# A change to a kernel

A Trainium2 kernel in raw Bass. Each change is traced through the code before it is run; then its result is given, and at the end why.

## The inputs

From the reference program:

~~~python
kernel_name = 'mk_flamingo_gated_d1_seqx_r4_e9f7d0'
~~~

The reference program's inputs, by name, type and shape:

~~~text
x: float32 [4, 512, 256]
ctx_1024: float32 [4, 512, 256]
mask_Bx1xSxS2_ik1: int32 [4, 1, 512, 512]
g_xattn: float32 [1]
g_ffn: float32 [1]
L0_xattn_adj: float32 [512, 512]
L0_xattn_Wq: float32 [256, 256]
L0_xattn_bq: float32 [256]
L0_xattn_Wk: float32 [256, 256]
L0_xattn_bk: float32 [256]
L0_xattn_Wv: float32 [256, 256]
L0_xattn_bv: float32 [256]
L0_xattn_Wo: float32 [256, 256]
L0_xattn_bo: float32 [256]
L0_ffn_gate_w: float32 [8, 256]
L0_ffn_w1: float32 [8, 256, 1024]
L0_ffn_b1: float32 [8, 1024]
L0_ffn_w2: float32 [8, 1024, 256]
L0_ffn_b2: float32 [8, 256]
~~~

## The kernel

This version passes the check below. Parts that the changes do not touch are left out, as marked.

~~~python
from contextlib import ExitStack
import concourse.bass as bass
from concourse import mybir
ALU = mybir.AluOpType
ACT = mybir.ActivationFunctionType
AX = mybir.AxisListType
F32 = mybir.dt.float32
BF16 = mybir.dt.bfloat16
I32 = mybir.dt.int32
ds = bass.ds
P = 128
EPS = 1e-5
SHUT = 1e28
BIG = 3e38
K_PARTS = (3, 3, 2)
PAIRS = sum(K_PARTS)
def build(nc, x, ctx_in, mask, g_xattn, g_ffn, adj, Wq, bq, Wk, bk, Wv, bv, Wo, bo,
          gate_w, w1, b1, w2, b2, out):
    B, S, E = x.shape
    X, _, DFF = w1.shape
    D = P // PAIRS
    H = E // D
    QT = S // P
    EC = E // P
    FC = DFF // P
    TOK = B * S
    NT = TOK // P
    SLOTS = NT + X - 1
    SLOTS_R = SLOTS + SLOTS % 2
    KNOWN = TOK - TOK // B
# ... lines 31 to 37 left out
    NG = H // HG
    QH = 2
    GROUPS = QH * NG
    QPG = QT // QH
    TPG = QPG * HG
    TILES = GROUPS * TPG
# ... lines 44 to 48 left out
    NS = 3
    NTB = 2
    LT = 4
# ... lines 52 to 55 left out
    FIRST_ACT = (5, PAIRS, 0, 0)
# ... lines 57 to 68 left out
    PRO = ["Wq", "Wk", "small", "next x", "next x", "next ctx", "next ctx", "next q", "next k", "next q", "next k",
           "Wv", "Wo", "gate"]
    PRE = len(PRO)
    FIRST_NEXT = PRO.index("next x")
# ... lines 73 to 75 left out
    USES = sorted([(10, "values", 0), (11, "values", 1)] + TAIL_A
                  + [(12, "next x", 0), (14, "next x", 1), (17, "next ctx", 0), (19, "next ctx", 1),
                     (21, "next q", 0), (26, "next k", 0), (30, "next q", 1), (35, "next k", 1)]
                  + [(45, "heads", 2), (46, "heads", 3), (50, "turn", 2), (52, "turn", 3), (53, "out", 2),
                     (56, "out", 3), (61, "normed", 2), (63, "gate", (2,)), (64, "normed", 3),
                     (66, "gate", (3,))], key=lambda use: use[0])
    LAST_USES = sorted([(10, "values", 0), (11, "values", 1), (13, "heads", 0), (14, "heads", 1), (16, "turn", 0),
                        (18, "turn", 1), (20, "out", 0), (22, "out", 1), (27, "normed", 0), (29, "normed", 1),
                        (31, "gate", (0, 1)), (39, "rank", 0), (45, "heads", 2), (46, "heads", 3), (48, "turn", 2),
                        (50, "turn", 3), (52, "out", 2), (54, "out", 3), (59, "normed", 2), (61, "gate", (2,)),
                        (62, "normed", 3), (64, "gate", (3,))], key=lambda use: use[0])
    NEXT_USES = [(k, w, a) for k, w, a in USES if w.startswith("next")]
    ACT_AT, VE_AT, ACT_QK_AT, VE_QK_AT = 1, 1, 2, 3
    OUT_STATS_AT = VE_AT + 1
    OUT_RSTD = ({32: 0, 36: 1, 56: 2, 59: 3}, {23: 0, 25: 1, 55: 2, 57: 3})
    ROW_STEPS = ({36: 0, 39: 1, 59: 2, 63: 3}, {25: 0, 27: 1, 57: 2, 59: 3})
    SHIFT_STEP, EXP_STEP, PICK_STEPS = (45, 33), (46, 34), ((47, 48, 49), (35, 36, 37))
    STATS_STEPS, RSTD_STEP, NORM_STEPS = (61, 62, 64, 65), 66, (67, 69, 71, 73)
    CAST_STEPS = {n + VE_QK_AT + 1: (i, w, a) for i, (n, w, a) in enumerate(USES)
                  if w in ("next q", "next k")}
# ... lines 96 to 102 stand in the diff
    WV_STEP, WO_STEP, GATE_STEP, FIRST_NORM_STEPS = 2, 4, 6, (2, 3, 4, 5)
    assert min(USES)[0] >= LAG and max(USES)[0] + 3 < LAG + TILES
    PER = len(USES)
    LAST_SHIFT = len(LAST_USES) - PER
    assert PER % 2 == 0 and len(NEXT_USES) == NEXT
    def at_step(uses, n):
        return [(i, w, a) for i, (k, w, a) in enumerate(uses) if k == n]
    def ready(b, i):
        return b * PER + (PRE + i + 1)
    def free(b, i):
        return b * (PER // 2) + (PRE + i) // 2
    def first_next(j):
        return FIRST_NEXT + j - PRE
    def setup_at(what):
        return PRO.index(what) - PRE
    with ExitStack() as st:
        def sb(name, shape, dt=F32):
            return st.enter_context(nc.sbuf_tensor(name, shape, dt))
        def sem(name):
            return st.enter_context(nc.semaphore(name))
# ... lines 123 to 145 left out
        ident = sb("ident", [P, P])
# ... lines 147 to 168 left out
        zrow = atT[0:1, 0].rearrange("p c q -> p (c q)")
# ... lines 170 to 189 left out
        empty = sb("empty", [P, TOK * X // P, 2], I32)
# ... lines 191 to 199 left out
        ones = sb("ones", [P, P], BF16)
# ... lines 201 to 215 left out
        bank = [st.enter_context(nc.psum_tensor(f"bank{i}", [P, 512], F32)) for i in range(8)]
        sc_bank, tr_bank, pv_bank, sp_bank = bank[0:NS], bank[NS:NS + NTB], bank[5], bank[6:8]
        x1_d = nc.dram_tensor("x1_d", [TOK + 1, E], F32, kind="Internal").ap()
        xn_d = nc.dram_tensor("xn_d", [TOK + 1, E], F32, kind="Internal").ap()
        slot_d = nc.dram_tensor("slot_d", [X * TOK + P, 2], I32, kind="Internal").ap()
        x_v = x.rearrange("b (t p) e -> b p t e", p=P)
        c_v = ctx_in.rearrange("b (t p) e -> b p t e", p=P)
        m_v = mask.rearrange("b o (t p) s -> b p (o t) s", p=P)
        adj_v = adj.rearrange("(t p) s -> p t s", p=P)
        xt_v = x.rearrange("b (t p) e -> (b t) p e", p=P)
        out_v = out.rearrange("b s e -> (b s) e")
        w1_v = w1.rearrange("x (k p) f -> x p k f", p=P)
        (s_small, s_gatew, s_bcast, s_x, s_ctx, s_mask, s_const, s_m, s_stat, s_mv, s_rstd,
         s_xn, s_p0, s_rest, s_p1, s_parts, s_stack, s_adjm, s_penal, s_v, s_score,
         s_xT, s_masked, s_shact, s_shpool, s_trans, s_cact, s_abs, s_pv, s_osb, s_tg, s_vinit) = [
            sem(n) for n in (
                "small", "gatew", "bcast", "x", "ctx", "mask", "const", "m", "stat", "mv",
                "rstd", "xn", "p0", "rest", "p1", "parts", "stack", "adjm", "penal", "v",
                "score", "xT", "masked", "shact", "shpool", "trans", "cact", "abs", "pv", "osb", "tg", "vinit")]
        s_wraw = [sem(f"wraw{w}") for w in range(4)]
        s_waited = [sem("waited0"), sem("waited1")]
        t_x, t_out = ([sem(f"{n}{k}") for k in range(2)] for n in ("t_xres", "t_out"))
        s_adj, s_perm = sem("adj"), sem("perm")
        s_first = [sem(f"first{g}") for g in range(NG)]
        r_fill, f_free = sem("r_fill"), sem("f_free")
        s_eps, t_eps, s_half = sem("eps"), sem("t_eps"), sem("half")
        s_md = [sem("md0"), sem("md1")]
        (t_rinv, t_attn, t_atT, t_x1, t_stat, t_mv, t_rstd, t_row, t_x2T, t_rowfree, r_dve, t_ones) = [
            sem("t_" + n) for n in (
                "rinv", "attn", "atT", "x1", "stat", "mv", "rstd", "row", "x2T", "rowfree", "r_dve", "ones")]
        (r_exp, r_sub, r_oh, r_pair, r_scat, r_free, r_ids, r_init, r_eid, r_w2,
         r_b2, r_mx, r_st, r_wt) = [sem("r_" + n) for n in (
             "exp", "sub", "oh", "pair", "scat", "free", "ids", "init", "eid",
             "w2", "b2", "mx", "st", "wt")]
        r_slots = [sem("r_slots0"), sem("r_slots1")]
        (f_xt, f_xgT, f_h, f_hT, f_y, f_tmp, f_out, f_gi, f_xi, f_si) = [
            sem("f_" + n) for n in ("xt", "xgT", "h", "hT", "y", "tmp", "out", "gi", "xi", "si")]
        e_dve, e_eid, e_slots, e_idx = (sem("e_" + n) for n in ("dve", "eid", "slots", "idx"))
        e_w1 = [sem(f"e_w1{u}") for u in range(len(ew1))]
        e_row, e_x1 = ([sem(f"e_{n}{u}") for u in range(EROWS)] for n in ("row", "x1"))
        e_sc = [sem(f"e_sc{u}") for u in range(EOUT)]
        f_w1 = [sem("f_w1_0"), sem("f_w1_1")]
        f_row = [sem("f_row0"), sem("f_row1")]
        f_x1 = [sem("f_x1_0"), sem("f_x1_1")]
        f_sc = [sem("f_sc0"), sem("f_sc1")]
        def xg_bank(u):
            return bank[0][:, u * E:(u + 1) * E]
        def h_bank(u, c):
            return bank[1 + 2 * u + c // 4][:, (c % 4) * P:(c % 4 + 1) * P]
        def y_bank(u):
# ... lines 266 to 272 stand in the diff
        FIRST = 16 * 2 * PAIRS
        STACKED = NQ * FIRST
        def place_of(h):
            m, near = divmod(h, H // EC)
            return near * EC + m
        def stack_in(eng, par, t, g, m0, m1, ranks, done):
            pairs = [(q, k) for q, n in enumerate(K_PARTS) for k in range(n)]
            for rank in ranks:
                a = pairs[rank][t]
                eng.dma_start(
                    stack[rank:P:PAIRS, par, t, g * HG * EC:(g + 1) * HG * EC].rearrange(
                        "p o (h m) s -> p (o h) m s", m=EC)[:, :, m0:m1].rearrange("p h m s -> p h (m s)"),
                    parts[g * (P // NQ):(g + 1) * (P // NQ), t, a, m0:m1].rearrange("p m s -> p (m s)")).then_inc(done, 16)
        def tile_of(n):
            g, r = divmod(n % TILES, TPG)
            qh, hg = divmod(g, NG)
            q2, j = divmod(r, HG)
            return g, qh * QPG + q2, q2, hg * HG + j, j
        @block.sync
        def _(sp):
# ... lines 293 to 300 left out
            sp.dma_start(rowsq[0:EC], bq.rearrange("(c p) -> c p", p=P)).then_inc(s_small, 16)
            sp.dma_start(rowsq[EC:2 * EC], bk.rearrange("(c p) -> c p", p=P)).then_inc(s_small, 16)
            sp.dma_start(maski[:], m_v[0]).then_inc(s_mask, 16)
            sp.dma_start(adjr[:], adj_v).then_inc(s_adj, 16)
            load_w(2)
            load_w(3)
            sp.dma_start(gate_r, gate_w).then_inc(s_gatew, 16)
            for dst, src in ((bvb[:], bv), (bob[:], bo)):
                sp.dma_start(dst, src.rearrange("(o e) -> o e", o=1).to_broadcast([P, E])).then_inc(s_bcast, 16)
            for n, g in enumerate((g_xattn, g_ffn)):
                sp.dma_start(gr[:, n:n + 1], g.rearrange("(o e) -> o e", o=1).to_broadcast([P, 1])).then_inc(s_bcast, 16)
            sp.wait_ge(s_xT, 2)
            sp.dma_start(xin[:], x_v[1]).then_inc(s_x, 16)
            sp.wait_ge(s_xT, 4)
            sp.dma_start(cin[:], c_v[1]).then_inc(s_ctx, 16)
            for m in range(EC):
                for g in range(NQ):
                    for t in range(2):
                        sp.wait_ge(s_parts, 2 * m + t + 1)
                        stack_in(sp, ds(0, 1), t, g, m, m + 1, range(FIRST_ACT[m * NQ + g] if t == 1 else 0, PAIRS),
                                 s_first[m * NQ + g])
            def load_xres(t, u):
                sp.dma_start(xres[:, u], xt_v[ds(t, 1)].rearrange("b p e -> p (b e)")).then_inc(t_x[u], 16)
            def rows_out(b, t, k):
                u = k % 2
                sp.wait_ge(t_row, b * 4 + k + 1)
                sp.dma_start(x1_d[ds((t + u) * P, P), :], rows[:, u, 0:E]).then_inc(t_out[u], 16)
                sp.dma_start(xn_d[ds((t + u) * P, P), :], rows[:, u, E:2 * E]).then_inc(t_out[u], 16)
            def next_xres(b, nxt, k):
                sp.wait_ge(t_x1, b * 4 + k + 1)
                if nxt is not None:
                    load_xres(nxt + k % 2, k % 2)
            def rows_free(b, k):
                for u in range(2):
                    sp.wait_ge(t_out[u], b * 64 + (16 * k + 32))
                    sp.wait_ge(t_x2T, b * 4 + k + u + 1)
                    sp.sem_inc(t_rowfree, 1)
            def tail_pair(b, t, k, nxt):
                for u in range(2):
                    next_xres(b, nxt, k + u)
                for u in range(2):
                    rows_out(b, t, k + u)
# ... lines 343 to 351 left out
            for b in range(B - 1):
# ... lines 353 to 363 left out
                for side in range(2):
                    sp.wait_ge(s_parts, (b + 1) * 4 + 3 + side)
                    for g in range(NQ):
                        stack_in(sp, par, side, g, 0, EC, range(PAIRS), s_stack)
# ... lines 368 to 376 left out
            sp.dma_start(b2b, b2.rearrange("(o x) e -> o (x e)", o=1).to_broadcast([P, X * E]).rearrange(
# ... lines 378 to 385 left out
            for s in range(EARLY):
                at = sp.value_load(base_i[0:1, s:s + 1], min_val=0, max_val=X * TOK)
# ... lines 388 to 397 left out
            sp.wait_ge(s_pv, B * GROUPS)
# ... lines 399 to 405 left out
            def load_slots(j, v, after=None):
                at = sp.value_load(base_i[0:1, ds(j + EARLY, 1)], min_val=0, max_val=X * TOK)
# ... lines 408 to 430 left out
        @block.gpsimd
        def _(po):
            po.memset(ident[:], 0.0).then_inc(s_const, 1)
            po.memset(ones[:], 1.0).then_inc(s_const, 1)
# ... lines 435 to 437 left out
            po.affine_select(out=ident[:], in_=ident[:], compare_op=ALU.not_equal, fill=1.0, base=0,
# ... lines 439 to 449 left out
            po.affine_select(out=ltri[:], in_=ones[:], compare_op=ALU.is_gt, fill=0.0, base=0,
# ... lines 451 to 461 left out
                n += 2
            numbers(seven[:], X, -1, X)
            numbers(region[:], X, TOK, 0)
            numbers(region0[:], X, TOK, 0)
            numbers(thr[:], NT, P, 0)
            numbers(slotn[:], SLOTS_R, 1, 0)
            po.memset(live[:, 0:1], 0.0).then_inc(s_const, 1)
            po.memset(live[:, 1:], 1.0).then_inc(s_const, 1)
            po.memset(dead[:, 0:1], 1e6).then_inc(s_const, 1)
            po.memset(dead[:, 1:], 0.0).then_inc(s_const, 1)
            po.memset(o_sb[:, :, 1, :], 1.0).then_inc(t_ones, 1)
            po.memset(logit[:], 0.0).then_inc(t_ones, 1)
            po.memset(empty[:, :, 0], TOK).then_inc(r_init, 1)
            po.memset(empty[:, :, 1], 0).then_inc(r_init, 1)
            po.memset(zrow, 0.0).then_inc(r_init, 1)
            po.wait_ge(r_init, 3)
            po.dma_start(slot_d[0:X * TOK].rearrange("(p s) a -> p s a", p=P), empty[:]).then_inc(r_fill, 16)
            po.dma_start(slot_d[X * TOK:], empty[:, 0]).then_inc(r_fill, 16)
            for d in (x1_d, xn_d):
                po.dma_start(d[TOK:TOK + 1, :], zrow).then_inc(r_fill, 16)
            def mask(b, qt):
                wait_apart(po, s_penal, b * QT + qt + 1)
                po.tensor_tensor(adjm[:, qt], adjr[:, qt], maski[:, qt].bitcast(F32), ALU.subtract
                                 ).then_inc(s_adjm, 1)
            def cast(b, i, t, m):
                wait_apart(po, s_md[i % 2], free(b, i) + 1)
                po.tensor_copy(parts[:, t, 1, m], rest[:]).then_inc(s_p1, 1)
            def split(t, m, nxt):
                po.wait_ge(s_p1, nxt * 4 + (2 * m + t + 1))
                po.tensor_tensor(parts[:, t, 2, m], rest[:], parts[:, t, 1, m], ALU.subtract).then_inc(s_parts, 1)
            po.wait_ge(s_adj, 16)
            for qt in range(QT // 2):
                mask(0, qt)
            norm(1)
            def tail_rstd(b, k):
                u = k % 2
                wait_apart(po, t_mv, b * 4 + k + 1)
                po.tensor_scalar(mv2[:, u, 1:2], mv2[:, u, 1:2], EPS, None, ALU.add).then_inc(t_eps, 1)
                po.wait_ge(t_eps, b * 4 + k + 1)
                po.tensor_tensor(rstd2[:, u:u + 1], mv2[:, u, 1:2], minus_half[:, 0:1],
# ... lines 502 to 507 left out
            def to_slots(t):
                po.indirect_dma_start(slot_d, bass.IndirectOffsetOnAxis(ap=posi[:, t:t + 1], axis=0),
                                      pair[:, t], None, bounds_check=X * TOK - 1,
                                      oob_is_err=False).then_inc(r_scat, 16)
            def slots_written(b):
                po.wait_ge(r_scat, b * (16 * QT) + 16 * QT)
                po.sem_inc(r_free, 1)
# ... lines 515 to 518 left out
            def early_normed(s):
                if s >= EROWS:
                    wait_apart(po, f_xt, s - EROWS + 1)
                po.indirect_dma_start(erow[s % EROWS][1], None, xn_d,
                                      bass.IndirectOffsetOnAxis(ap=eidx[:, s:s + 1], axis=0)
                                      ).then_inc(e_row[s % EROWS], 16)
# ... lines 525 to 530 left out
            def early_scatter(s):
                wait_apart(po, f_out, s + 1)
                po.indirect_dma_start(out_v, bass.IndirectOffsetOnAxis(ap=eidx[:, s:s + 1], axis=0),
                                      eout[:, s % EOUT], None, bounds_check=TOK - 1,
                                      oob_is_err=False).then_inc(e_sc[s % EOUT], 16)
            def step(b, n, last=False):
                if (n < TILES or not last) and n % 8 not in ACT_SHIFTS:
                    m = n % TILES % NB
                    wait_apart(po, s_masked, b * TILES + n + 1)
                    po.tensor_scalar(prob[:, m], prob[:, m], -1.0, negmax[:, m:m + 1], ALU.mult, ALU.add
                                     ).then_inc(s_shpool, 1)
                if n in OUT_RSTD[last]:
                    tail_rstd(b, OUT_RSTD[last][n])
                if n == SLOT_STEPS[last][0]:
                    pairs(b)
                if n in SLOT_STEPS[last]:
                    to_slots(SLOT_STEPS[last].index(n))
                if n == SCATTERED_STEP[last]:
                    slots_written(b)
                if n in LATE_MASK_STEPS:
                    if b > 0 and LATE_MASK_STEPS[n] == QT // 2:
                        wait_apart(po, s_masked, b * TILES)
                    mask(b, LATE_MASK_STEPS[n])
# ... lines 554 to 559 stand in the diff
                if n in CAST_STEPS:
                    i, what, m = CAST_STEPS[n]
                    cast(b, i, int(what == "next k"), m)
                if n in SPLIT_STEPS:
                    i, what, m = SPLIT_STEPS[n]
                    split(int(what == "next k"), m, b + 1)
                if n in MASK_STEPS:
                    if MASK_STEPS[n] == 0:
                        wait_apart(po, s_masked, b * TILES + TILES // 2)
                    mask(b + 1, MASK_STEPS[n])
            po.wait_ge(r_fill, 64)
            for n in range(LAG):
                step(0, n)
            for b in range(B - 1):
                for n in range(LAG, LAG + TILES):
# ... lines 575 to 582 stand in the diff
            early_x(2)
            for k in range(2):
                tail_rstd(B, k)
            for s in range(EROWS, EARLY):
                early_normed(s)
            early_x(EROWS)
            pairs(B)
            for t in range(QT):
                to_slots(t)
            early_scatter(0)
            early_scatter(1)
            early_x(EROWS + 1)
            early_scatter(2)
            def gather_normed(j, i, v):
                wait_apart(po, r_slots[v], i * 16 + 16)
                po.tensor_copy(gidx[:, v:v + 1], slots[:, ds(j + EARLY, 1), 0]).then_inc(f_gi, 1)
                wait_apart(po, f_gi, j + 1)
                po.indirect_dma_start(rows[:, v, E:2 * E], None, xn_d,
# ... lines 601 to 610 left out
            def scatter(j, v):
                wait_apart(po, f_si, j + 1)
                po.indirect_dma_start(out_v, bass.IndirectOffsetOnAxis(ap=sidx[:, v:v + 1], axis=0),
                                      orow[:, v], None, bounds_check=TOK - 1,
                                      oob_is_err=False).then_inc(f_sc[v], 16)
            def scattered(i, v):
                po.wait_ge(f_sc[v], i * 16 + 16)
                po.sem_inc(f_free, 1)
# ... lines 619 to 638 left out
                hand_on(i * 2 + 2, i, 0, i + 2)
            hand_on(LATE - 3, (LATE - 4) // 2, 1, LATE // 2 - 1)
            for j in range(LATE - 2, LATE):
                hand_on(j, (j - 1) // 2, j % 2, None, more=False)
        @block.tensor
        def _(pe):
            def bank_free(b, i):
                k = PRE + i
                if b > 0 or k >= 2:
                    pe.wait_ge(s_md[k % 2], free(b, i))
                return sp_bank[k % 2]
            pe.wait_ge(s_const, 3)
            def turn_w(w, i):
                pe.wait_ge(s_wraw[w], 16)
                o = bank_free(0, i)
                for k in range(EC):
                    for m in range(EC):
# ... lines 656 to 664 stand in the diff
            turn_w(1, setup_at("Wk"))
            pe.wait_ge(s_small, 48)
            pe.wait_ge(s_perm, 1)
            nr, nq = X * FC, 2 * EC
            o = bank_free(0, setup_at("small"))
            pe.transpose(o[:, 0:nr], rowsm, ident[0:nr, 0:nr])
            pe.transpose(o[:, nr:nr + nq], rowsp.rearrange("c g d h -> c (g d h)"), ident[0:nq, 0:nq]).then_inc(s_m, 1)
            def turn_in(b, i, src, k):
                o = bank_free(b, i)
                for t in range(QT):
                    mm = pe.transpose(o[:, t * P:(t + 1) * P], src[:, t, k * P:(k + 1) * P], ident[:])
                mm.then_inc(s_m, 1)
            def project(b, i, w, src, m, k):
                o = bank_free(b, i) if k == 0 else sp_bank[i % 2]
                mm = pe.matmul(o[:], wT[:, w, k, m * P:(m + 1) * P], src[:, k],
                               start=k == 0, stop=k == EC - 1)
                if k == EC - 1:
                    mm.then_inc(s_m, 1)
            def next_use(b, i, what, k, nxt):
                if what == "next x":
# ... lines 685 to 687 left out
                if what == "next ctx":
# ... lines 689 to 691 left out
                if what == "next q":
# ... lines 693 to 695 left out
                if what == "next k":
# ... lines 697 to 699 left out
            def next_rest(b, i, what, k):
                if what == "next q":
                    project(b, i, 0, xT, k, 1)
                if what == "next k":
# ... lines 704 to 711 left out
            def tail_use(b, i, what, k):
                if what == "rank":
                    pe.wait_ge(r_oh, b + 1)
                    o = bank_free(b, i)
                    for t in range(QT):
                        pe.matmul(o[:, QT * X:(QT + 1) * X], ones[:], onehot[:, t], start=t == 0,
# ... lines 718 to 720 left out
                    for t in range(QT - 1):
                        for t2 in range(t + 1, QT):
                            mm = pe.matmul(o[:, t2 * X:(t2 + 1) * X], ones[:], onehot[:, t], start=False,
# ... lines 724 to 736 left out
                if what == "heads":
                    o = bank_free(b, i)
                    for a in range(NG):
                        mm = pe.transpose(o[:, a * P:(a + 1) * P], o_sb[:, a, int(k < 2), u * P:(u + 1) * P],
                                          ident[:])
                if what == "turn":
                    pe.wait_ge(t_attn, b * 4 + k + 1)
                    o = bank_free(b, i)
                    for c in range(EC):
                        mm = pe.transpose(o[:, c * P:(c + 1) * P], attn[:, u, c * P:(c + 1) * P], ident[:])
# ... lines 747 to 751 left out
                if what == "normed":
                    pe.wait_ge(t_row, b * 4 + k + 1)
                    o = bank_free(b, i)
                    for c in range(EC):
                        mm = pe.transpose(o[:, c * P:(c + 1) * P], rows[:, u, E + c * P:E + (c + 1) * P],
                                          ident[:])
# ... lines 758 to 766 left out
            def transposes(b, n):
# ... lines 768 to 773 left out
                for c in range(QT):
                    mm = pe.transpose(tr_bank[n % NTB][:, c * P:(c + 1) * P], prob[:, n % TILES % NB, c * P:(c + 1) * P],
                                      ident[:])
                mm.then_inc(s_trans, 1)
            def weigh(b, g, c):
                if c == 0:
                    pe.wait_ge(s_cact, b * TILES + TPG * (g + 1))
                    pe.wait_ge(s_osb, b * GROUPS + (g + 2))
                hg = g % NG
                for j in range(HG):
                    mm = pe.matmul(pv_bank[32 * j:32 * j + 32, (g % 2) * HALF:(g % 2 + 1) * HALF],
                                   vals[:, c, hg * HG + j, :], pt[:, g % 2, c, j, :],
                                   start=c == 0, stop=c == QT - 1)
                if c == QT - 1:
                    mm.then_inc(s_pv, 1)
            def step(b, n, uses, last=False):
                if n < TILES or not last:
                    if n < NG * TPG and n % TPG == 0 and b == 0:
                        pe.wait_ge(s_first[n // TPG], FIRST)
# ... lines 793 to 795 left out
                if LT <= n and (n < TILES + LT or not last):
                    transposes(b, n - LT)
                if n >= LP + TPG and (n - LP) % TPG in (0, 2):
                    g, c = divmod(n - LP - TPG, TPG)
                    if g == 0 and c == 0:
                        pe.wait_ge(s_v, b * 2 + 2)
                    weigh(b, g, c)
                    weigh(b, g, c + 1)
                for i, what, k in at_step(uses, n - 1):
                    if what.startswith("next"):
                        next_rest(b, i, what, k)
                for i, what, k in at_step(uses, n):
                    if what == "heads" and k == 2:
                        pe.wait_ge(s_osb, b * GROUPS + (NG + 2))
                    if what == "values":
                        values(b, i, k)
                    elif what.startswith("next"):
                        next_use(b, i, what, k, b + 1)
                    else:
                        tail_use(b, i, what, k)
            keep_busy(8)
            for j, (n, what, k) in enumerate(NEXT_USES):
                next_use(0, first_next(j), what, k, 0)
# ... lines 819 to 827 stand in the diff
                    turn_w(3, setup_at("Wo"))
                if n == GATE_STEP:
                    pe.wait_ge(s_gatew, 16)
                    o = bank_free(0, setup_at("gate"))
                    for k in range(EC):
                        mm = pe.transpose(o[:, k * X:(k + 1) * X], gate_r[:, k * P:(k + 1) * P], ident[0:X, 0:X])
                    mm.then_inc(s_m, 1)
            for b in range(B - 1):
                for n in range(LAG, LAG + TILES):
                    step(b, n, USES)
            def early_turn(s):
                pe.wait_ge(e_row[s % EROWS], 16 * (s // EROWS + 1))
                for k in range(EC):
                    mm = pe.transpose(xg_bank(s % 2)[:, k * P:(k + 1) * P],
                                      erow[s % EROWS][1][:, k * P:(k + 1) * P], ident[:])
                mm.then_inc(f_xt, 1)
            def early_hidden(s, half):
                u = s % 2
                w = s % len(ew1)
                if half == 0:
                    pe.wait_ge(e_w1[w], 16 * (s // len(ew1) + 1))
                    pe.wait_ge(f_xgT, s + 1)
                for c in range(half * FC // 2, (half + 1) * FC // 2):
                    for k in range(EC):
                        mm = pe.matmul(h_bank(u, c), ew1[w][:, k, c * P:(c + 1) * P], xgT[:, u, k],
                                       start=k == 0, stop=k == EC - 1)
                    mm.then_inc(f_h, 1)
            def early_y(s, half):
                u = s % 2
                e = pe.value_load(eid[0:1, s:s + 1], min_val=0, max_val=X - 1)
                if half == 0:
                    pe.wait_ge(f_tmp, s + (2 if s in (1, 2) else 1))
                    pe.wait_ge(r_w2, 16 * X)
                for c in range(half * FC // 2, (half + 1) * FC // 2):
                    pe.wait_ge(f_hT, s * FC + c + 1)
                    w = w2s[:, ds(e, 1), c, :].rearrange("p x e -> p (x e)")
                    mm = pe.matmul(early_y_bank(s), hT[:, u, c], w, start=c == 0, stop=c == FC - 1)
                if half == 1:
                    mm.then_inc(f_y, 1)
            def last_tail(what, k=0):
                i = next(i for i, (n, w, a) in enumerate(TAIL_A) if w == what and (what == "gate" or a == k))
# ... lines 869 to 879 stand in the diff
            last_tail("heads", 1)
            early_hidden(0, 1)
            early_turn(1)
            last_tail("turn", 0)
            last_tail("turn", 1)
            early_hidden(1, 0)
            last_tail("out", 0)
            last_tail("out", 1)
            early_hidden(1, 1)
            early_y(0, 0)
            early_y(0, 1)
            early_turn(2)
            last_tail("normed", 0)
            last_tail("normed", 1)
            early_hidden(2, 0)
            last_tail("gate")
            early_hidden(2, 1)
# ... lines 897 to 899 left out
            for s in range(2, EARLY):
                if s + 1 < EARLY:
                    early_turn(s + 1)
                for half in range(2):
                    early_y(s, half)
                if s + 1 < EARLY:
                    for half in range(2):
                        early_hidden(s + 1, half)
            def turn_rows(i, v):
                pe.wait_ge(f_row[v], i * 16 + 16)
                for k in range(EC):
                    mm = pe.transpose(xg_bank((v + EARLY) % 2)[:, k * P:(k + 1) * P], rows[:, v, E + k * P:E + (k + 1) * P],
                                      ident[:])
# ... lines 913 to 940 left out
        @block.scalar
        def _(act):
# ... lines 943 to 953 left out
            act.activation(rowsp.rearrange("c g d h -> c g h d"), rowsq.rearrange("c (g h d) -> c g h d", h=HG, d=D),
                           ACT.Copy).then_inc(s_perm, 1)
# ... lines 956 to 962 left out
            def next_use(b, i, what, k, nxt):
                o = sp_bank[i % 2]
                act.wait_ge(s_m, ready(b, i))
                if what in ("next x", "next ctx"):
                    dst = xT if what == "next x" else cT
                    act.activation(dst[:, k], o[:], ACT.Copy).then_inc(s_xT, 1)
                    act.wait_ge(s_xT, nxt * 4 + (1 if what == "next x" else 3) + k)
                    act.sem_inc(s_md[i % 2], 1)
                else:
                    t = int(what == "next k")
                    if nxt == 1:
                        for g in range(NG):
                            act.wait_ge(s_first[g], FIRST)
# ... lines 976 to 979 left out
            def tail_use(b, i, what, k):
# ... lines 981 to 987 left out
                act.sem_inc(s_md[i % 2], 1)
# ... lines 989 to 999 left out
            def step(b, n, uses, last=False):
                c = n - LE
                if 0 <= c and (c < TILES or not last):
                    g, qt, q2, h, j = tile_of(c)
                    act.wait_ge(s_trans, b * TILES + c + 1)
                    if c >= 2 * TPG:
                        act.wait_ge(s_pv, b * GROUPS + (c // TPG - 1))
# ... lines 1007 to 1009 left out
                if n >= LO + TPG and (n - LO) % TPG == 0:
                    g = (n - LO) // TPG - 1
                    act.wait_ge(s_pv, b * GROUPS + g + 1)
                    act.activation(o_sb[:, g % NG, g // NG], pv_bank[:, (g % 2) * HALF:(g % 2 + 1) * HALF],
# ... lines 1014 to 1018 left out
                for i, what, k in at_step(uses, n - ACT_AT):
                    if what in ("next x", "next ctx"):
                        next_use(b, i, what, k, b + 1)
                    elif not what.startswith("next"):
                        tail_use(b, i, what, k)
                for i, what, k in at_step(uses, n - ACT_QK_AT):
                    if what in ("next q", "next k"):
# ... lines 1026 to 1034 left out
            for j, (n, what, k) in enumerate(NEXT_USES):
                next_use(0, first_next(j), what, k, 0)
                if (what, k) == ("next ctx", 1):
                    take_abs(0, 0)
                    shut_out(0, 0)
                if (what, k) == ("next k", 0):
                    take_abs(0, 1)
                    shut_out(0, 1)
                if (what, k) == ("next q", 1):
                    act.wait_ge(s_parts, 2)
                    stack_in(act, ds(0, 1), 1, 0, 0, 1, range(FIRST_ACT[0]), s_first[0])
            stack_in(act, ds(0, 1), 1, 1, 0, 1, range(FIRST_ACT[1]), s_first[1])
# ... lines 1047 to 1060 left out
                    act.wait_ge(s_bcast, 64)
                    act.activation(tg[:], gr[:], ACT.Tanh).then_inc(s_tg, 1)
            for b in range(B - 1):
                for n in range(LAG, LAG + TILES):
                    step(b, n, USES)
            def turned_rows(s, u):
                act.wait_ge(f_xt, s + 1)
                act.activation(xgT[:, u], xg_bank(u).rearrange("p (k q) -> p k q", k=EC),
                               ACT.Copy).then_inc(f_xgT, 1)
            def hidden(s, u, e, half):
                act.wait_ge(f_h, s * FC + (half + 1) * (FC // 2))
                for c in range(half * FC // 2, (half + 1) * FC // 2):
                    act.activation(hT[:, u, c], h_bank(u, c), ACT.Relu, bias=b1c[:, ds(e * FC + c, 1)]
                                   ).then_inc(f_hT, 1)
            def expert_of(s):
                return act.value_load(eid[0:1, ds(s, 1)], min_val=0, max_val=X - 1)
            def last_tail(what, k):
                i = next(i for i, (n, w, a) in enumerate(TAIL_A) if w == what and a == k)
# ... lines 1079 to 1088 stand in the diff
            hidden(0, 0, e, 1)
            turned_rows(1, 1)
            last_tail("turn", 0)
            last_tail("turn", 1)
            e = expert_of(1)
            hidden(1, 1, e, 0)
            hidden(1, 1, e, 1)
            turned_rows(2, 0)
            last_tail("normed", 0)
            last_tail("normed", 1)
            e = expert_of(2)
            hidden(2, 0, e, 0)
            route_exp(B)
            hidden(2, 0, e, 1)
            turned_rows(3, 1)
            for s in range(3, EARLY):
                e = expert_of(s)
                for half in range(2):
                    hidden(s, s % 2, e, half)
                if s + 1 < EARLY:
                    turned_rows(s + 1, (s + 1) % 2)
            def expert(j, v, last=False):
                u = (v + EARLY) % 2
                e = act.value_load(eid[0:1, ds(j + EARLY, 1)], min_val=0, max_val=X - 1)
                for half in range(2):
                    hidden(j + EARLY, u, e, half)
                if not last:
                    turned_rows(j + (EARLY + 1), 1 - u)
            act.wait_ge(r_eid, 1)
            turned_rows(EARLY, EARLY % 2)
# ... lines 1119 to 1123 left out
        @block.vector
        def _(ve):
            def norm_stats(b, t):
                ve.wait_ge(s_x, b * 16 + 16)
                ve.bn_stats(stats[:, t], xin[:, t]).then_inc(s_stat, 1)
                wait_apart(ve, s_stat, b * QT + t + 1)
                ve.bn_aggr(mv[:, t], stats[:, t]).then_inc(s_mv, 1)
# ... lines 1131 to 1134 left out
            def next_use(b, i, what, m, nxt):
                if what not in ("next q", "next k"):
                    return
                t = int(what == "next k")
# ... lines 1139 to 1145 left out
            def values(b, i, h):
# ... lines 1147 to 1154 left out
                ve.sem_inc(s_md[i % 2], 1)
            def tail_use(b, i, what, k):
                o = sp_bank[i % 2]
                if what == "heads":
# ... lines 1159 to 1163 left out
                    ve.tensor_tensor(attn[:, u].rearrange("p (h d) -> p h d", d=D), o4[:, :, 0:D],
                                     rinv[:, u].rearrange("p (h o) -> p h o", o=1).to_broadcast([P, H, D]),
                                     ALU.mult).then_inc(t_attn, 1)
                    ve.wait_ge(t_attn, b * 4 + k + 1)
                    ve.sem_inc(s_md[i % 2], 1)
# ... lines 1169 to 1198 left out
            def per_tile(ap):
                return ap.rearrange("p (t o) -> p t o", o=1).to_broadcast([P, QT, X])
            def per_expert(ap):
                return ap.rearrange("p (o x) -> p o x", o=1).to_broadcast([P, QT, X])
# ... lines 1203 to 1245 left out
            def per_slot(ap):
                return ap.rearrange("p (s o) -> p s o", o=1).to_broadcast([P, EARLY, X])
            def per_slot_expert(ap):
                return ap.rearrange("p (o x) -> p o x", o=1).to_broadcast([P, EARLY, X])
            def early_count():
                early(ve.tensor_tensor(cnt[:], region[:], region0[:], ALU.subtract))
                early(ve.tensor_tensor(cmp_t[:, :, 1:NT], cnt[:].rearrange("p (x o) -> p x o", o=1).to_broadcast([P, X, NT - 1]),
                                       thr[:, 1:NT].rearrange("p (o t) -> p o t", o=1).to_broadcast([P, X, NT - 1]),
                                       ALU.is_ge))
            def early_tiles():
                early(ve.tensor_reduce(tiles[:], cmp_t[:, :, 1:NT], AX.X, ALU.add))
                early(ve.tensor_scalar(span[:], tiles[:], -float(P), float(TOK), ALU.mult, ALU.add))
# ... lines 1258 to 1266 left out
            def early_base():
# ... lines 1268 to 1270 left out
                ve.tensor_scalar(base_i[:, 0:EARLY], bf[:, 0:EARLY], float(X * TOK), None, ALU.min).then_inc(e_eid, 1)
# ... lines 1272 to 1280 left out
            def early_span():
                early(ve.tensor_scalar(stepd[:], stepd[:], float(P), float(TOK), ALU.mult, ALU.add))
            gate_i = next(i for i, (n, w, k) in enumerate(USES) if w == "gate")
            last_gate_i = next(i for i, (n, w, k) in enumerate(LAST_USES) if w == "gate")
            def step(b, n, uses, last=False):
# ... lines 1286 to 1296 left out
                for i, what, k in at_step(uses, n - VE_AT):
                    if what == "values":
                        values(b, i, k)
                    elif not what.startswith("next"):
# ... lines 1301 to 1341 left out
                if not last and b + 2 < B:
                    if n in STATS_STEPS:
                        norm_stats(b + 2, STATS_STEPS.index(n))
                    if n in NORM_STEPS:
                        norm(b + 2, NORM_STEPS.index(n))
            for t in range(QT):
                norm_stats(0, t)
            for t in range(QT):
                norm(0, t)
            small = setup_at("small")
            ve.wait_ge(s_md[small % 2], free(0, small) + 1)
            for j, (n, what, m) in enumerate(NEXT_USES):
                i = first_next(j)
                next_use(0, i, what, m, 0)
                if what in ("next q", "next k"):
                    t = int(what == "next k")
                    ve.wait_ge(s_md[i % 2], free(0, i) + 1)
                    ve.tensor_copy(parts[:, t, 1, m], rest[:]).then_inc(s_p1, 1)
# ... lines 1360 to 1367 stand in the diff
                    norm(1, FIRST_NORM_STEPS.index(n))
            ve.wait_ge(s_tg, 2)
            ve.wait_ge(s_bcast, 64)
            ve.wait_ge(s_vinit, 2)
            ve.wait_ge(s_const, 19)
            ve.wait_ge(t_ones, 2)
            ve.wait_ge(r_fill, 64)
            ve.sem_inc(t_rowfree, 2)
            ve.sem_inc(r_free, 1)
            ve.sem_inc(s_osb, 2)
            for b in range(B - 1):
                for n in range(LAG, LAG + TILES):
                    step(b, n, USES)
            for n in range(LAG, LO + TILES + 1):
                step(B - 1, n, LAST_USES, True)
            ve.sem_inc(f_free, 2)
            ve.sem_inc(f_tmp, 2)
            def expert_out(s, e, y, x, o, w):
                ve.tensor_tensor(o, y, b2b[:, ds(e, 1), :].rearrange("p x e -> p (x e)"), ALU.add).then_inc(f_tmp, 1)
                ve.wait_ge(f_tmp, s + 3)
                ve.scalar_tensor_tensor(out=o, in0=o, scalar=w, in1=x, op0=ALU.mult, op1=ALU.add).then_inc(f_out, 1)
            def early_out(s):
                e = ve.value_load(eid[0:1, s:s + 1], min_val=0, max_val=X - 1)
                ve.wait_ge(f_y, s + 1)
                ve.wait_ge(e_x1[s % EROWS], 16 * (s // EROWS + 1))
                if s >= EOUT:
                    ve.wait_ge(e_sc[s % EOUT], 16 * (s // EOUT))
                expert_out(s, e, early_y_bank(s), erow[s % EROWS][0], eout[:, s % EOUT],
                           slots[:, s].bitcast(F32)[:, 1:2])
            def last_tail(what, k=0):
                i = next(i for i, (n, w, a) in enumerate(TAIL_A) if w == what and (what == "gate" or a == k))
# ... lines 1399 to 1424 left out
            then(ve.tensor_tensor(cmp_t[:], cnt[:].rearrange("p (x o) -> p x o", o=1).to_broadcast([P, X, NT]),
                                  thr[:].rearrange("p (o t) -> p o t", o=1).to_broadcast([P, X, NT]), ALU.is_gt))
# ... lines 1427 to 1437 left out
            then(ve.tensor_tensor(cmp_l, slot_l.rearrange("p (s o) -> p s o", o=1).to_broadcast([P, LATE_R, X]),
                                  src[:].rearrange("p (o x) -> p o x", o=1).to_broadcast([P, LATE_R, X]), ALU.is_ge))
            then(ve.tensor_reduce(ef_l, cmp_l, AX.X, ALU.add))
            then(ve.tensor_scalar(eid[:, EARLY:], ef_l, float(X - 1), None, ALU.min))
            then(ve.tensor_tensor(cmp_l, cmp_l,
                                  span[:].rearrange("p (o x) -> p o x", o=1).to_broadcast([P, LATE_R, X]), ALU.mult))
            then(ve.tensor_reduce(bf_l, cmp_l, AX.X, ALU.add))
            then(ve.scalar_tensor_tensor(out=bf_l, in0=slot_l, scalar=float(P), in1=bf_l, op0=ALU.mult, op1=ALU.add))
            ve.tensor_scalar(base_i[:, EARLY:], bf_l, least[:, 0:1], float(X * TOK), ALU.add, ALU.min).then_inc(r_eid, 1)
# ... lines 1447 to 1483 left out
~~~

## The check

Each version is built for the chip and then run in the instruction-level simulator with its race detector on. The run must end, and the outputs must be finite and agree with the reference within bounds. A version can fail by a data race, a semaphore race, a deadlock, NaN or inf, wrong values, a read of memory that it has not written, or a refusal by the build. The simulator fills memory that was never written with NaN and refuses most reads of bytes that still belong to an earlier tile.

## Change 1, to the kernel above

~~~diff
--- before.py
+++ after.py
@@ -96,7 +96,7 @@
     SPLIT_STEPS = {n + 1: use for n, use in CAST_STEPS.items()}
     SLOT_STEPS, SCATTERED_STEP = ((53, 55, 57, 59), (41, 43, 45, 47)), (72, 60)
     TABLE_STEPS = (41, 42, 43, 44, 45, 48, 49, 50, 51, 52, 57, 58)
-    INDEX_STEP = TILES - 2
+    INDEX_STEP, NORMED_STEPS = TILES - 5, (TILES - 5, TILES - 2)
     ABS_STEPS = {29: 0, 34: 1, 40: 2, 45: 3}
     SHUT_STEPS = {31: 0, 36: 1, 44: 2, 48: 3}
     MASK_STEPS, LATE_MASK_STEPS = {42: 0, 44: 1}, {13: 2, 15: 3}
@@ -266,7 +266,7 @@
             return bank[5 + u][:, 0:E]
         def early_y_bank(s):
             return y_bank(0 if s == 1 else s % 2)
-        block = st.enter_context(nc.Block())
+        block = st.enter_context(nc.Block(no_gpsimd_drain=True))
         def wait_apart(eng, s, value):
             eng.wait_ge(s, value)
             eng.sem_inc(s_waited[eng is nc.vector], 1)
@@ -554,6 +554,8 @@
                 if last:
                     if n == INDEX_STEP:
                         early_index()
+                    if n in NORMED_STEPS:
+                        early_normed(NORMED_STEPS.index(n))
                     return
                 if n == RSTD_STEP and b + 2 < B:
                     norm(b + 2)
@@ -575,8 +577,6 @@
                     step(b, n)
             for n in range(LAG, LAG + TILES):
                 step(B - 1, n, True)
-            early_normed(0)
-            early_normed(1)
             early_x(0)
             early_normed(2)
             early_x(1)
@@ -656,9 +656,9 @@
                         mm = pe.transpose(o[:, k * E + m * P:k * E + (m + 1) * P],
                                           wraw[:, w, m, k * P:(k + 1) * P], ident[:])
                 mm.then_inc(s_m, 1)
-            def keep_busy(n):
+            def keep_busy(n, o=bank[0]):
                 for _ in range(n):
-                    pe.matmul(bank[0][:, 0:2 * P], ones[:], ident[:].bitcast(BF16), start=True, stop=True)
+                    pe.matmul(o[:, 0:2 * P], ones[:], ident[:].bitcast(BF16), start=True, stop=True)
             keep_busy(15)
             turn_w(0, setup_at("Wq"))
             keep_busy(16)
@@ -819,9 +819,14 @@
                 next_rest(0, first_next(j), what, k)
             pe.wait_ge(s_parts, 2)
             keep_busy(46)
+            for landed in range(2 * PAIRS - 4, 2 * PAIRS):
+                pe.wait_ge(s_first[0], 16 * landed)
+                keep_busy(3)
             pe.wait_ge(t_ones, 2)
             for n in range(LAG):
                 step(0, n, USES)
+                if n < LT:
+                    keep_busy(5, pv_bank)
                 if n == WV_STEP:
                     turn_w(2, setup_at("Wv"))
                 if n == WO_STEP:
@@ -869,11 +874,11 @@
                 tail_use(B, i + LAST_SHIFT, what, TAIL_A[i][2])
             for n in range(LAG, TILES + LT):
                 step(B - 1, n, LAST_USES, True)
-            for c in range(QT):
-                weigh(B - 1, GROUPS - 1, c)
             pe.wait_ge(s_masked, B * TILES)
             pe.wait_ge(e_eid, 1)
             early_turn(0)
+            for c in range(QT):
+                weigh(B - 1, GROUPS - 1, c)
             early_hidden(0, 0)
             pe.wait_ge(s_osb, B * GROUPS + 2)
             last_tail("heads", 0)
@@ -1079,10 +1084,10 @@
                 tail_use(B, i + LAST_SHIFT, what, k)
             for n in range(LAG, TILES + LE):
                 step(B - 1, n, LAST_USES, True)
+            turned_rows(0, 0)
             act.wait_ge(s_pv, B * GROUPS)
             act.activation(o_sb[:, (GROUPS - 1) % NG, (GROUPS - 1) // NG],
                            pv_bank[:, (GROUPS - 1) % 2 * HALF:((GROUPS - 1) % 2 + 1) * HALF], ACT.Copy).then_inc(s_osb, 1)
-            turned_rows(0, 0)
             act.wait_ge(e_eid, 1)
             e = expert_of(0)
             hidden(0, 0, e, 0)
@@ -1360,8 +1365,9 @@
                     ve.wait_ge(s_p1, 2 * m + t + 1)
                     ve.tensor_tensor(parts[:, t, 2, m], rest[:], parts[:, t, 1, m], ALU.subtract
                                      ).then_inc(s_parts, 1)
-            for t in range(QT):
-                norm_stats(1, t)
+                if (what, m) == ("next q", 1):
+                    for t in range(QT):
+                        norm_stats(1, t)
             for n in range(LAG):
                 step(0, n, USES)
                 if n in FIRST_NORM_STEPS:
~~~

### Trace

1. Hunks in order.
- Constants: `INDEX_STEP` goes from TILES-2 to TILES-5, and `NORMED_STEPS` is new.
- Block: `no_gpsimd_drain=True`.
- GpSimd `step`: `early_normed(0)` and `(1)` now run inside the last steps, and their old calls go. This touches `erow`, `eidx`, `e_row[0]`, `e_row[1]` and `xn_d`.
- `keep_busy` takes a bank argument.
- Tensor prologue: four waits on `s_first[0]`, each with 3 dummy matmuls on bank 0, then 5 dummies on `pv_bank` (bank 5) in steps 0 to 3.
- Tensor end: `early_turn(0)` moves before the last `weigh` calls.
- Scalar end: `turned_rows(0, 0)` moves before the `s_pv` wait.
- Vector prologue: `norm_stats(1, t)` moves into the loop, after ("next q", 1).

2. Numbers. `PAIRS = sum((3, 3, 2))` = 8, and `FIRST = 16 * 2 * PAIRS` = 256. `FIRST_ACT` is (5, 8, 0, 0). The four `FIRST_ACT` entries are indexed by `m * NQ + g`. The `32 * j` placement in `weigh` fits HG = 4. `INDEX_STEP = TILES - 5` sits next to SCATTERED_STEP 60 and TABLE_STEPS ending at 58, which is consistent with TILES = 64, so the index step becomes 59 and the normed steps 59 and 62.

3. GpSimd, step 59. `early_index()` now runs before `slots_written(b)` at step 60, where it used to run after, at 62. Does the index wait on something that step 60 gives? `slots_written` waits `r_scat` and then does `po.sem_inc(r_free, 1)`. The body of `early_index` and the sync lines that fill `e_slots` are left out. If sync waits `r_scat` itself, the scatters issued at steps 41 to 47 satisfy it without step 60. If it waits `r_free`, there would be a cycle. The printed lines show no wait on `r_free` by sync, so this gives no finding.

4. Can other engines advance far enough while GpSimd sits at step 59? The tensor engine transposes tile n-4 at step n, so step 62 needs shifted tile 58, which GpSimd has already handed on or ScalarE owns. The tail rstd steps for the last batch are 23, 25, 55 and 57, all earlier. The table work ends at vector step 58. No printed wait closes a cycle here.

5. `early_normed(0)` and `(1)`: with s < EROWS the `f_xt` wait is skipped if EROWS is at least 2. The later call `early_normed(2)` and the loop from EROWS agree with that. Each uses its own semaphore `e_row[s % EROWS]`, so `early_turn` waits 16 on a count that only one DMA meets. Where `erow` is placed is left out, so an alias with attention buffers cannot be judged.

6. Tensor and scalar ends. `early_turn(0)` writes bank 0 columns 0:E after `pe.wait_ge(s_masked, B * TILES)`, so the score reads of bank 0 are over. It needs `e_row[0]`, issued by GpSimd at step 59, which does not wait for the last `s_pv`. ScalarE then runs `turned_rows(0, 0)`, which waits `f_xt` 1 before `s_pv`. The tensor engine gives `f_xt` first and `s_pv` second, so the two orders agree. The first hidden matmuls still follow `weigh`.

7. `keep_busy(5, pv_bank)` in steps 0 to 3. The output is bank 5, columns 0:256, 256 fp32 values, within one bank. The operands are `ones` bf16 [128,128] and `ident` viewed as bf16 [128,256], both already used that way. `weigh` is first called at n >= LP + TPG, with TPG = 8, so after step 3 on the same in-order engine. Its `start=c == 0` clears the bits. ScalarE reads bank 5 only after `s_pv`. No one else touches the bank here, so it closes.

8. `norm_stats(1, t)` waits `s_x` at 32. Sync issues `x_v[1]` after `sp.wait_ge(s_xT, 2)`, which the two "next x" uses give before ("next q", 1) in NEXT_USES order. `stats` of batch 0 was consumed by `bn_aggr` and `mv` by `norm(0, t)` earlier, and the vector queue has since waited on `s_md` results downstream of that norm. GpSimd's `norm(1)` still follows `s_mv`. Nothing that sync needs before that load waits for this work. It closes.

9. The new waits:
`for landed in range(2 * PAIRS - 4, 2 * PAIRS): pe.wait_ge(s_first[0], 16 * landed)`.
The values are 192, 208, 224 and 240. Who increments `s_first[0]`? `stack_in` issues one DMA per rank, each `.then_inc(done, 16)`. For m = 0, g = 0, t = 0 sync issues 8. For t = 1, sync issues ranks 5 to 7 (3 DMAs). ScalarE issues `range(FIRST_ACT[0])`, 5 DMAs, into the same `s_first[0]`. That is 16 DMAs from two queues, 256 in all.

10. Is there an order among these 16? Sync issues them back to back with a wait only on `s_parts` between t = 0 and t = 1, and ScalarE issues its five after `s_parts` 2. No DMA waits for another's completion. The Trainium skill's DMA page says completion is not FIFO per issuing engine, and that two in-flight DMAs sharing a semaphore can fill one another's counts.

So 192 may be met by any mixture: all eight t = 0 copies plus four of eight t = 1 copies, from sync or ScalarE, or partial counts of all sixteen. Different increments can meet the same wait. Only 256 is unambiguous, and the old code waited on `s_first[0]` at FIRST alone, here and in ScalarE's `act.wait_ge(s_first[g], FIRST)`.

11. Does it matter that only dummy matmuls follow? For values, no: `step(0, 0)` still waits FIRST before reading the stack, so no stale data enters a score. The dummies write bank 0 before any score and read only constants. The ambiguity of the wait itself remains, though, and the check names a semaphore race as a failure apart from a data race.

12. Other DMA counts in the printed code, for comparison: `s_bcast` 64 is all four copies, `r_fill` 64 is all four fills, `r_w2` 16*X is read in full, and `s_wraw`, `e_row`, `e_sc` have one semaphore per slot. The partial wait is new in kind.

13. `no_gpsimd_drain=True` only alters the block's end. Whether the last scatters are awaited stands in left-out lines, so it stays undecided and would come later.

14. Weighing: the partial waits on `s_first[0]` come in the prologue, before anything else in doubt, and they are ambiguous on every schedule, since nothing orders the sixteen DMAs. The possible cycle at step 59 rests on unseen lines and is later. Values should be right and no deadlock shows. The forecast is a failure by a semaphore race at the wait for 192 on `s_first[0]`.

Verdict before the run: it fails with a semaphore race (chance of passing: 13 in 100).

### Result

The version failed with a semaphore race.

~~~text
SemaphoreRace: PE (I-2089) waits for semaphore $144 first0 >= 192, which can be met by SP (I-73) (incremented it to 16), SP (I-74) (incremented it to 32), SP (I-75) (incremented it to 48), SP (I-76) (incremented it to 64), Activation (I-6391) (incremented it to 80), SP (I-77) (incremented it to 96), Activation (I-6392) (incremented it to 112), SP (I-78) (incremented it to 128), Activation (I-6393) (incremented it to 144), SP (I-79) (incremented it to 160), Activation (I-6394) (incremented it to 176), SP (I-80) (incremented it to 192) and also by SP (I-76) (incremented it to 64), Activation (I-6391) (incremented it to 80), SP (I-77) (incremented it to 96), Activation (I-6392) (incremented it to 112), SP (I-78) (incremented it to 128), Activation (I-6393) (incremented it to 144), SP (I-79) (incremented it to 160), Activation (I-6394) (incremented it to 176), SP (I-80) (incremented it to 19
~~~

## Trying a fix

Steps 9 and 10 found it: the message's PE wait for `first0` >= 192 is the loop's first, `16 * landed` at `landed` = 12, with SP and Activation increments mixed; its text is cut. The repair must drop the partial counts and keep the twelve dummies.

~~~diff
--- before.py
+++ after.py
@@ -820,7 +820,5 @@
             pe.wait_ge(s_parts, 2)
             keep_busy(46)
-            for landed in range(2 * PAIRS - 4, 2 * PAIRS):
-                pe.wait_ge(s_first[0], 16 * landed)
-                keep_busy(3)
+            keep_busy(12)
             pe.wait_ge(t_ones, 2)
             for n in range(LAG):
~~~

All four partial waits go, 192 to 240, and `step(0, 0)` still waits for `FIRST` = 256, which only all sixteen copies meet. The twelve dummies read constants and write bank 0 before any score, so they need no wait. The pacing by landed copies is lost. What the first fault may have hidden is the early gathers, the moved `turned_rows(0, 0)`, whose buffer placement is left out, and the missing drain; a pass is still likelier. Chance of passing: 82 in 100.

The patched version passed the check.

The run confirms that, with the four waits gone, no race or deadlock shows and the values agree; the patched version was not run on a chip. The patch cures the fault: `s_first[0]` is again waited on only at `FIRST`. It keeps the twelve dummies and gives up their pacing by landed copies. The early gathers, the moved `turned_rows(0, 0)` and the missing drain passed together, and none was tested alone.

## Why change 1 failed

The message reports that different sets of increments can meet one wait. The rule is that a wait for at least a count races when an increment that it did not count can stand in for one that it counted, being ordered neither after the wait nor after the increments that it counted. The Trainium skill's DMA page supports it, since an intermediate value does not tell which bytes landed. Before the change, the printed waits on `s_first[0]` asked for the full total, which leaves no choice of increments.

On a chip these four waits gate only dummy matmuls on constants, so any subset is harmless there: the objection is the checker's.

The trace in hindsight. Steps 9 and 10 decided it, and they hold. Step 11 rightly kept values out of it.

Steps 3, 5 and 13 rested on left-out lines. The patched version keeps `INDEX_STEP`, `NORMED_STEPS` and `no_gpsimd_drain=True`, so its pass settles the cycle doubt of step 3 for the simulator, and no alias or unawaited scatter was reported there.

To carry over. When a wait is added on a semaphore that several in-flight DMAs increment, count all the increments: a threshold below their total races unless each increment that it leaves out is ordered after the wait or after the increments that it counts.
